# A change to a kernel

A Trainium2 kernel in Tile for eight cores. Each change is traced through the code before it is run; then its result is given, and at the end why.

## The reference

~~~python
import numpy as np
import jax
import jax.numpy as jnp
def _softmax(x, axis=-1):
    return jax.nn.softmax(x, axis=axis)
def _gelu(x):
    return jax.nn.gelu(x, approximate=True)
def _silu(x):
    return jax.nn.silu(x)
def _sigmoid(x):
    return jax.nn.sigmoid(x)
def _layernorm(x, axis=-1, eps=1e-05):
    m = jnp.mean(x, axis=axis, keepdims=True)
    v = jnp.var(x, axis=axis, keepdims=True)
    return (x - m) / jnp.sqrt(v + eps)
def _scatter_add(tgt, idx, src, axis=0):
    return tgt.at[idx].add(src)
def _segment_sum(src, seg, n):
    return jax.ops.segment_sum(src, seg, n)
kernel_name = 'mk_seq_preln_d1_jaxref_r4_a450f1'
def setup_float32(seed: int=0):
    np.random.seed(seed)
    _w = jnp.asarray
    def _L0_attn_setup():
        import jax, jax.numpy as jnp
        import numpy as np
        EPS = 1e-05
        def layer_norm(x, w, b):
            mu = jnp.mean(x, axis=-1, keepdims=True)
            var = jnp.var(x, axis=-1, keepdims=True)
            return (x - mu) / jnp.sqrt(var + EPS) * w + b
        key = jax.random.key(0)
        B, N, C = (4, 1024, 256)
        H = 16
        MW = 4 * C
        ks = jax.random.split(key, 8)
        s = 0.02
        return {'x': jax.random.normal(ks[0], (B, N, C), dtype=jnp.float32), 'ln1_w': jnp.ones((C,), jnp.float32), 'ln1_b': jnp.zeros((C,), jnp.float32), 'q_w': jax.random.normal(ks[1], (C, C), jnp.float32) * s, 'q_b': jnp.zeros((C,), jnp.float32), 'k_w': jax.random.normal(ks[2], (C, C), jnp.float32) * s, 'k_b': jnp.zeros((C,), jnp.float32), 'v_w': jax.random.normal(ks[3], (C, C), jnp.float32) * s, 'v_b': jnp.zeros((C,), jnp.float32), 'o_w': jax.random.normal(ks[4], (C, C), jnp.float32) * s, 'o_b': jnp.zeros((C,), jnp.float32), 'ln2_w': jnp.ones((C,), jnp.float32), 'ln2_b': jnp.zeros((C,), jnp.float32), 'fc_w': jax.random.normal(ks[5], (MW, C), jnp.float32) * s, 'fc_b': jnp.zeros((MW,), jnp.float32), 'proj_w': jax.random.normal(ks[6], (C, MW), jnp.float32) * s, 'proj_b': jnp.zeros((C,), jnp.float32)}
    _L0_attn_in = _L0_attn_setup()
    def _L0_ffn_setup():
        import jax, jax.numpy as jnp
        import numpy as np
        HIDDEN = 256
        INTER = 1024
        key = jax.random.key(0)
        k1, k2, k3, k4, k5 = jax.random.split(key, 5)
        hidden_states = jax.random.normal(k1, (4, 512, HIDDEN), dtype=jnp.float32)
        W1 = jax.random.normal(k2, (HIDDEN, INTER), dtype=jnp.float32) * (1.0 / np.sqrt(HIDDEN))
        b1 = jax.random.normal(k3, (INTER,), dtype=jnp.float32) * 0.02
        W2 = jax.random.normal(k4, (INTER, HIDDEN), dtype=jnp.float32) * (1.0 / np.sqrt(INTER))
        b2 = jax.random.normal(k5, (HIDDEN,), dtype=jnp.float32) * 0.02
        return {'hidden_states': hidden_states, 'W1': W1, 'b1': b1, 'W2': W2, 'b2': b2}
    _L0_ffn_in = _L0_ffn_setup()
    _d = {'L0_attn_x': _L0_attn_in['x'], 'L0_attn_ln1_w': _L0_attn_in['ln1_w'], 'L0_attn_ln1_b': _L0_attn_in['ln1_b'], 'L0_attn_q_w': _L0_attn_in['q_w'], 'L0_attn_q_b': _L0_attn_in['q_b'], 'L0_attn_k_w': _L0_attn_in['k_w'], 'L0_attn_k_b': _L0_attn_in['k_b'], 'L0_attn_v_w': _L0_attn_in['v_w'], 'L0_attn_v_b': _L0_attn_in['v_b'], 'L0_attn_o_w': _L0_attn_in['o_w'], 'L0_attn_o_b': _L0_attn_in['o_b'], 'L0_attn_ln2_w': _L0_attn_in['ln2_w'], 'L0_attn_ln2_b': _L0_attn_in['ln2_b'], 'L0_attn_fc_w': _L0_attn_in['fc_w'], 'L0_attn_fc_b': _L0_attn_in['fc_b'], 'L0_attn_proj_w': _L0_attn_in['proj_w'], 'L0_attn_proj_b': _L0_attn_in['proj_b'], 'L0_ffn_W1': _L0_ffn_in['W1'], 'L0_ffn_b1': _L0_ffn_in['b1'], 'L0_ffn_W2': _L0_ffn_in['W2'], 'L0_ffn_b2': _L0_ffn_in['b2']}
    _x0 = _d['L0_attn_x']
    _d['L0_attn_x'] = jax.random.normal(jax.random.fold_in(jax.random.key(0), 1), (8, 1024, 256), dtype=_x0.dtype)
    del _x0
    return _d
def reference_float32(L0_attn_x, L0_attn_ln1_w, L0_attn_ln1_b, L0_attn_q_w, L0_attn_q_b, L0_attn_k_w, L0_attn_k_b, L0_attn_v_w, L0_attn_v_b, L0_attn_o_w, L0_attn_o_b, L0_attn_ln2_w, L0_attn_ln2_b, L0_attn_fc_w, L0_attn_fc_b, L0_attn_proj_w, L0_attn_proj_b, L0_ffn_W1, L0_ffn_b1, L0_ffn_W2, L0_ffn_b2):
    def _L0_attn_ref(x, ln1_w, ln1_b, q_w, q_b, k_w, k_b, v_w, v_b, o_w, o_b, ln2_w, ln2_b, fc_w, fc_b, proj_w, proj_b):
        import jax, jax.numpy as jnp
        import numpy as np
        EPS = 1e-05
        def layer_norm(x, w, b):
            mu = jnp.mean(x, axis=-1, keepdims=True)
            var = jnp.var(x, axis=-1, keepdims=True)
            return (x - mu) / jnp.sqrt(var + EPS) * w + b
        B, N, C = x.shape
        H = 16
        D = C // H
        xn = layer_norm(x, ln1_w, ln1_b)
        q = (xn @ q_w.T + q_b).reshape(B, N, H, D).transpose(0, 2, 1, 3)
        k = (xn @ k_w.T + k_b).reshape(B, N, H, D).transpose(0, 2, 1, 3)
        v = (xn @ v_w.T + v_b).reshape(B, N, H, D).transpose(0, 2, 1, 3)
        q = jax.nn.elu(q) + 1.0
        k = jax.nn.elu(k) + 1.0
        kv = jnp.einsum('bhnd,bhne->bnde', k, v)
        qkv = jnp.einsum('bhnd,bnde->bhne', q, kv)
        k_sum = k.sum(axis=1)
        qk = jnp.einsum('bhnd,bnd->bhn', q, k_sum)
        attn = qkv / qk[..., None]
        attn = attn.transpose(0, 2, 1, 3).reshape(B, N, C)
        attn = attn @ o_w.T + o_b
        x = x + attn
        xn2 = layer_norm(x, ln2_w, ln2_b)
        h = jax.nn.gelu(xn2 @ fc_w.T + fc_b, approximate=False)
        x = x + (h @ proj_w.T + proj_b)
        return x
    def _L0_ffn_ref(hidden_states, W1, b1, W2, b2):
        import jax, jax.numpy as jnp
        import numpy as np
        HIDDEN = 256
        INTER = 1024
        h = jax.nn.relu(jnp.einsum('bsh,hi->bsi', hidden_states, W1) + b1)
        return jnp.einsum('bsi,ih->bsh', h, W2) + b2
    x = L0_attn_x
    x = x + _L0_attn_ref(_layernorm(x, axis=-1), L0_attn_ln1_w, L0_attn_ln1_b, L0_attn_q_w, L0_attn_q_b, L0_attn_k_w, L0_attn_k_b, L0_attn_v_w, L0_attn_v_b, L0_attn_o_w, L0_attn_o_b, L0_attn_ln2_w, L0_attn_ln2_b, L0_attn_fc_w, L0_attn_fc_b, L0_attn_proj_w, L0_attn_proj_b)
    x = x + _L0_ffn_ref(_layernorm(x, axis=-1), L0_ffn_W1, L0_ffn_b1, L0_ffn_W2, L0_ffn_b2)
    return x
_drawn_inputs = setup_float32
def setup_float32(seed=0):
    import zlib
    import numpy as np
    out = dict(_drawn_inputs(seed))
    spreads = {'L0_attn_ln1_w': (1.0, 0.6),
     'L0_attn_ln1_b': (0.0, 0.8),
     'L0_attn_q_b': (0.0, 2.0),
     'L0_attn_k_b': (0.0, 0.8),
     'L0_attn_v_b': (0.0, 0.8),
     'L0_attn_o_b': (0.0, 0.1),
     'L0_attn_ln2_w': (1.0, 0.6),
     'L0_attn_ln2_b': (0.0, 0.8),
     'L0_attn_fc_b': (0.0, 0.464),
     'L0_attn_proj_b': (0.0, 0.1)}
    factors = {'L0_attn_q_w': 8.0,
     'L0_attn_k_w': 8.0,
     'L0_attn_v_w': 4.232,
     'L0_attn_o_w': 4.007,
     'L0_ffn_b1': 8.0,
     'L0_ffn_b2': 6.186}
    for name, (base, spread) in spreads.items():
        noise = np.random.default_rng([zlib.crc32(name.encode()), seed]).standard_normal(out[name].shape)
        drawn = base * np.exp(spread * noise) if base else spread * noise
        out[name] = jnp.asarray(drawn.astype(out[name].dtype))
    for name, factor in factors.items():
        out[name] = (out[name] * factor).astype(out[name].dtype)
    return out
def setup_inputs():
    return {k: jnp.asarray(v).astype(jnp.bfloat16) for k, v in setup_float32(0).items()}
def reference(**inputs):
    out = reference_float32(**{k: v.astype(jnp.float32) for k, v in inputs.items()})
    return jax.tree.map(lambda v: v.astype(jnp.bfloat16), out)
~~~

## The kernel

This version passes the check below.

~~~python
from contextlib import ExitStack
import concourse.libnrt as L
from concourse import mybir
from concourse.masks import make_identity
ACT = mybir.ActivationFunctionType
ALU = mybir.AluOpType
BF = mybir.dt.bfloat16
F32 = mybir.dt.float32
ET = mybir.EngineType
EPS = 1e-5
NG = 4
def input_shard_spec():
    return {"L0_attn_x": (("core_a", "core_b", "hbm"), None, None)}
def kernel(tc, ins, outs):
    nc = tc.nc
    V, S, PL, PE, SY = nc.vector, nc.scalar, nc.gpsimd, nc.tensor, nc.sync
    x, out = ins["L0_attn_x"], outs[0]
    g = {k[3:]: v for k, v in ins.items()}
    outv = out[:, :, :].rearrange("r (p t) c -> p r t c", p=128)
    xv = x[0, :, :].rearrange("(p t) c -> p t c", p=128)
    scr = {n: [nc.dram_tensor(f"scr_{n}{i}", [256, 256], BF) for i in range(NG)] for n in "kqva"}
    def row(t):
        return t[:, :].rearrange("(p a) c -> p a c", a=2)
    def packs(t):
        return t[:, :].rearrange("(k u) (h d) -> (u h) k d", u=8, h=16)
    with ExitStack() as es:
        cp = es.enter_context(tc.sbuf_pool(name="const", bufs=1))
        wk = es.enter_context(tc.sbuf_pool(name="work", bufs=1))
        ps = es.enter_context(tc.psum_pool(name="psum", bufs=1))
        def psT(shape):
            return ps.tile(shape, BF, name="psT", tag="T", bufs=2)
        def psM(shape):
            return ps.tile(shape, F32, name="psM", tag="mm", bufs=4)
        def psA(shape):
            return ps.tile(shape, F32, name="psA", tag="acc", bufs=2)
        man = es.enter_context(tc.manual_schedule(engines={ET.PE, ET.SP, ET.Pool, ET.DVE, ET.Activation}))
        xg = [cp.tile([128, 2, 256], BF, name=f"x{i}") for i in range(NG)]
        raw = {}
        def load_x(i):
            SY.dma_start(out=xg[i][:], in_=xv[:, 2 * i : 2 * i + 2, :])
        def load_w(eng, name, key, a):
            t = cp.tile([128, a, g[key].shape[1]], BF, name=f"raw_{name}")
            eng.dma_start(out=t[:], in_=g[key][:, :].rearrange("(a p) c -> p a c", p=128))
            raw[name] = t
        rows = {}
        def load_rows(eng, name, keys):
            n = sum(g[k].shape[0] // 128 for k in keys)
            t = cp.tile([n, 128], BF, name=f"rows_{name}")
            r0 = 0
            for key in keys:
                m = g[key].shape[0] // 128
                eng.dma_start(out=t[r0 : r0 + m, :], in_=g[key][:].rearrange("(a c) -> a c", c=128))
                r0 += m
            rows[name] = t
        bro = {}
        def load_b(eng, key):
            t = cp.tile([128, 256], BF, name=f"b_{key}")
            eng.dma_start(out=t[:], in_=g[key][:].partition_broadcast(128))
            bro[key] = t
        kbt = cp.tile([128, 256], BF, name="kbt")
        qbt = cp.tile([128, 256], BF, name="qbt")
        qbr = cp.tile([1, 256], BF, name="qbr")
        V.memset(kbt[:], 1.0 / 128.0)
        V.memset(qbt[:], 1.0 / 128.0)
        kbx = cp.tile([1, 256], BF, name="kbx")
        load_x(0)
        load_w(S, "k", "attn_k_w", 2)
        load_x(1)
        load_w(S, "v", "attn_v_w", 2)
        load_x(2)
        load_w(S, "q", "attn_q_w", 2)
        load_x(3)
        load_rows(PL, "a", ("attn_ln1_w", "attn_ln1_b"))
        ident = cp.tile([128, 128], BF, name="ident")
        make_identity(nc, ident[:])
        PL.dma_start(out=kbx[:], in_=g["attn_k_b"][:].rearrange("(a c) -> a c", a=1))
        PL.dma_start(out=qbr[:], in_=g["attn_q_b"][:].rearrange("(a c) -> a c", a=1))
        load_b(SY, "attn_v_b")
        load_w(SY, "o", "attn_o_w", 2)
        load_rows(SY, "b", ("attn_ln2_w", "attn_ln2_b", "attn_fc_b", "ffn_b1"))
        load_b(SY, "attn_o_b")
        load_b(SY, "attn_proj_b")
        load_b(SY, "ffn_b2")
        load_w(SY, "fc", "attn_fc_w", 8)
        load_w(SY, "p", "attn_proj_w", 2)
        load_w(SY, "w1", "ffn_W1", 2)
        load_w(SY, "w2", "ffn_W2", 8)
        ones = cp.tile([128, 128], BF, name="ones")
        V.memset(ones[:], 1.0)
        nh = cp.tile([128, 2], F32, name="nh")
        V.memset(nh[:], -0.5)
        cbias = cp.tile([128, 1], F32, name="cbias")
        V.memset(cbias[:], -1.0)
        Kbd = [cp.tile([128, 32, 128], BF, name=f"Kbd{j}") for j in range(2)]
        Qbd = [cp.tile([128, 32, 128], BF, name=f"Qbd{j}") for j in range(2)]
        Va = [cp.tile([128, 32, 17], BF, name=f"Va{j}") for j in range(2)]
        for j in range(2):
            V.memset(Va[j][:, :, 16:17], 1.0)
        V.memset(Kbd[0][:].bitcast(F32), 0.0)
        PL.memset(Qbd[0][:].bitcast(F32), 0.0)
        def columns(name):
            n = rows[name].shape[0]
            t = cp.tile([128, n], F32, name=f"cols_{name}")
            p = psT([128, n])
            PE.transpose(p[:], rows[name][:], ident[0:n, 0:n])
            V.tensor_copy(out=t[:], in_=p[:])
            return t
        wT = {}
        def trans_small(name, eng):
            p = psT([128, 2, 256])
            for cc in range(2):
                for oc in range(2):
                    PE.transpose(p[:, cc, oc * 128 : oc * 128 + 128], raw[name][:, oc, cc * 128 : cc * 128 + 128], ident[:])
            t = cp.tile([128, 2, 256], BF, name=f"wT_{name}")
            if name == "q":
                for cc in range(2):
                    V.tensor_copy(out=t[:, cc, :].rearrange("p (d h) -> p h d", d=16), in_=p[:, cc, :].rearrange("p (h d) -> p h d", d=16))
            elif eng is S:
                S.activation(t[:], p[:], ACT.Copy)
            else:
                V.tensor_copy(out=t[:], in_=p[:])
            wT[name] = t
        def stats(src, tag, eps):
            mv = wk.tile([128, 2, 2], F32, name=f"mv{tag}")
            for t in range(2):
                st = wk.tile([128, 6], F32, name="st", tag="st", bufs=4)
                V.bn_stats(out=st[:], in_=src[:, t, :])
                V.bn_aggr(out=mv[:, t, :], in_=st[:])
            return mv, rstd(mv, tag, eps)
        def rstd(mv, tag, eps):
            ve = wk.tile([128, 2], F32, name=f"ve{tag}")
            V.tensor_scalar(ve[:], mv[:, :, 1], eps, None, ALU.add)
            r = wk.tile([128, 2], F32, name=f"r{tag}")
            PL.tensor_tensor(r[:], ve[:], nh[:], ALU.pow)
            return r
        def norm(eng, dst, src, mv, r):
            for t in range(2):
                eng.tensor_scalar(dst[:, t, :], src[:, t, :], mv[:, t, 0:1], r[:, t : t + 1], ALU.subtract, ALU.mult)
        def trans_z(z):
            p = psT([128, 2, 256])
            for cc in range(2):
                for t in range(2):
                    PE.transpose(p[:, cc, t * 128 : t * 128 + 128], z[:, t, cc * 128 : cc * 128 + 128], ident[:])
            return p
        def bc(t):
            return t[:].rearrange("p (a c) -> p a c", a=1).broadcast_to([128, 2, 256])
        mvr1 = [None] * NG
        za = [None] * NG
        xnT = [None] * NG
        tm = [{} for _ in range(NG)]
        at = [None] * NG
        y0b = [None] * NG
        xpb = [None] * NG
        def ln1_stats(i):
            mvr1[i] = stats(xg[i], f"a{i}", EPS * EPS / (1.0 + EPS))
        def ln1_norm(i):
            z = wk.tile([128, 2, 256], BF, name=f"z{i}", tag="za", bufs=3)
            norm(V, z, xg[i], *mvr1[i])
            za[i] = z
        def ln1_trans(i):
            p = trans_z(za[i])
            t = wk.tile([128, 2, 256], BF, name=f"xnT{i}", tag="xnT", bufs=2)
            S.activation(t[:, 0, :], p[:, 0, :], ACT.Identity, bias=ca[:, 2:3], scale=w1s[:, 0:1])
            V.tensor_scalar(t[:, 1, :], p[:, 1, :], w1s[:, 1:2], ca[:, 3:4], ALU.mult, ALU.add)
            xnT[i] = t
        def qkv(i, name):
            pp = psM([128, 2, 256])
            bt = {"k": kbt, "q": qbt, "v": None}[name]
            for t in range(2):
                for cc in range(2):
                    PE.matmul(pp[:, t, :], xnT[i][:, cc, t * 128 : t * 128 + 128], wT[name][:, cc, :], start=cc == 0, stop=bt is None and cc == 1)
                if bt is not None:
                    PE.matmul(pp[:, t, :], ones[:], bt[:], start=False, stop=True)
            r = wk.tile([128, 2, 256], BF, name=f"tm_{name}", tag=f"tm_{name}", bufs=4)
            if bt is not None:
                ek = wk.tile([128, 2, 256], BF, name="ek", tag="ek", bufs=2)
                S.activation(ek[:], pp[:], ACT.Exp, bias=cbias[:, 0:1])
                V.scalar_tensor_tensor(r[:], ek[:], 1.0, pp[:], ALU.min, ALU.max)
            else:
                V.tensor_tensor(r[:], pp[:], bc(bro["attn_v_b"]), ALU.add)
            PL.dma_start(out=row(scr[name][i]), in_=r[:])
        def regroup(i, name, eng=SY):
            sl = i % 2
            if name == "v":
                eng.dma_start(out=Va[sl][:, :, 0:16], in_=packs(scr["v"][i]))
                return
            dst = (Kbd if name == "k" else Qbd)[sl]
            src = scr[name][i][:, :].rearrange("(k u) (h d) -> u h k d", u=8, h=16)
            for u in range(8):
                eng.dma_start(out=dst[u * 16 : u * 16 + 16, :, u * 16 : u * 16 + 16], in_=src[u])
        def attn(i):
            sl = i % 2
            ao = wk.tile([128, 32, 16], BF, name="ao", tag="ao", bufs=2)
            kvs = []
            for hf in range(2):
                kvp = psM([128, 16, 17])
                for k in range(16):
                    PE.matmul(kvp[:, k, :], Kbd[sl][:, hf * 16 + k, :], Va[sl][:, hf * 16 + k, :], start=True, stop=True)
                t = wk.tile([128, 16, 17], BF, name="kvs", tag="kvs", bufs=2)
                S.activation(t[:], kvp[:], ACT.Copy)
                kvs.append(t)
            for hf in range(2):
                op = psM([128, 16, 17])
                for k in range(16):
                    PE.matmul(op[:, k, :], Qbd[sl][:, hf * 16 + k, :], kvs[hf][:, k, :], start=True, stop=True)
                rd = wk.tile([128, 16, 1], F32, name="rd", tag="rd", bufs=2)
                V.reciprocal(rd[:], op[:, :, 16:17])
                V.tensor_tensor(ao[:, hf * 16 : hf * 16 + 16, :], op[:, :, 0:16], rd[:].broadcast_to([128, 16, 16]), ALU.mult)
            PL.dma_start(out=packs(scr["a"][i]), in_=ao[:])
            t = wk.tile([128, 2, 256], BF, name="at", tag="at", bufs=2)
            PL.dma_start(out=t[:], in_=row(scr["a"][i]))
            at[i] = t
        def prep(i):
            mv = mvr1[i][0]
            r0 = rstd(mv, f"y{i}", EPS)
            y = wk.tile([128, 2, 256], BF, name="yy", tag="yy", bufs=2)
            norm(V, y, xg[i], mv, r0)
            yb = wk.tile([128, 2, 256], BF, name=f"y0b{i}")
            PL.tensor_tensor(yb[:], y[:], bc(bro["attn_o_b"]), ALU.add)
            y0b[i] = yb
            xp = wk.tile([128, 2, 256], BF, name=f"xpb{i}")
            PL.tensor_tensor(xp[:], xg[i][:], bc(bro["attn_proj_b"]), ALU.add)
            xpb[i] = xp
        xx = [None] * NG
        zb = [None] * NG
        z2T = [None] * NG
        hT = [None] * NG
        zc = [None] * NG
        x3b = [None] * NG
        z3T = [None] * NG
        fT = [None] * NG
        ot = [wk.tile([128, 2, 256], BF, name=f"ot{i}") for i in range(NG)]
        def o_stage(i):
            p = trans_z(at[i])
            aT = wk.tile([128, 2, 256], BF, name="aT", tag="aT", bufs=2)
            S.activation(aT[:], p[:], ACT.Copy)
            op = psA([128, 2, 256])
            for t in range(2):
                for j in range(2):
                    PE.matmul(op[:, t, :], aT[:, j, t * 128 : t * 128 + 128], wT["o"][:, j, :], start=j == 0, stop=j == 1)
            a = wk.tile([128, 2, 256], BF, name="x1", tag="x1", bufs=2)
            V.tensor_tensor(a[:], op[:], y0b[i][:], ALU.add)
            mv, r = stats(a, f"b{i}", EPS)
            z = wk.tile([128, 2, 256], BF, name="zb", tag="zb", bufs=2)
            norm(V, z, a, mv, r)
            zb[i] = z
            s = wk.tile([128, 2, 256], BF, name=f"xx{i}")
            PL.tensor_tensor(s[:], a[:], xpb[i][:], ALU.add)
            xx[i] = s
        def ln2_trans(i):
            p = trans_z(zb[i])
            t = wk.tile([128, 2, 256], BF, name="z2T", tag="z2T", bufs=2)
            S.activation(t[:, 0, :], p[:, 0, :], ACT.Identity, bias=b2c[:, 0:1], scale=w2c[:, 0:1])
            V.tensor_scalar(t[:, 1, :], p[:, 1, :], w2c[:, 1:2], b2c[:, 1:2], ALU.mult, ALU.add)
            z2T[i] = t
        def up(wt, zt, bias, func, tag):
            hdst = wk.tile([128, 8, 256], BF, name=tag, tag=tag, bufs=2)
            for hp in range(4):
                p = psM([128, 2, 256])
                for u in range(2):
                    hc = hp * 2 + u
                    for cc in range(2):
                        PE.matmul(p[:, u, :], wt[:, cc, hc * 128 : hc * 128 + 128], zt[:, cc, :], start=cc == 0, stop=cc == 1)
                for u in range(2):
                    hc = hp * 2 + u
                    S.activation(hdst[:, hc, :], p[:, u, :], func, bias=bias[:, hc : hc + 1])
            return hdst
        def down(wt, ht):
            p = psA([128, 2, 256])
            for t in range(2):
                for hc in range(8):
                    PE.matmul(p[:, t, :], ht[:, hc, t * 128 : t * 128 + 128], wt[:, hc, :], start=hc == 0, stop=hc == 7)
            return p
        def fc(i):
            hT[i] = up(fcT, z2T[i], fcb, ACT.Gelu, "hT")
        def proj(i):
            p = down(pT, hT[i])
            a = wk.tile([128, 2, 256], BF, name="x3", tag="x3", bufs=2)
            V.tensor_tensor(a[:], p[:], xx[i][:], ALU.add)
            mv, r = stats(a, f"c{i}", EPS)
            z = wk.tile([128, 2, 256], BF, name="zc", tag="zc", bufs=2)
            norm(V, z, a, mv, r)
            zc[i] = z
            s = wk.tile([128, 2, 256], BF, name=f"x3b{i}")
            PL.tensor_tensor(s[:], a[:], bc(bro["ffn_b2"]), ALU.add)
            x3b[i] = s
        def ln3_trans(i):
            p = trans_z(zc[i])
            t = wk.tile([128, 2, 256], BF, name="z3T", tag="z3T", bufs=2)
            V.tensor_copy(out=t[:], in_=p[:])
            z3T[i] = t
        def ffn1(i):
            fT[i] = up(raw["w1"], z3T[i], ffb, ACT.Relu, "fT")
        def ffn2(i):
            p = down(raw["w2"], fT[i])
            V.tensor_tensor(ot[i][:], p[:], x3b[i][:], ALU.add)
        ln1_stats(0)
        trans_small("k", S)
        ca = columns("a")
        w1s = cp.tile([128, 2], F32, name="w1s")
        V.tensor_scalar(w1s[:], ca[:, 0:2], (1.0 + EPS) ** -0.5, None, ALU.mult)
        ln1_norm(0)
        ln1_trans(0)
        V.tensor_tensor(kbt[0:1, :], kbt[0:1, :], kbx[:], ALU.add)
        qkv(0, "k")
        ln1_stats(1)
        trans_small("v", S)
        qkv(0, "v")
        trans_small("q", V)
        V.tensor_tensor(qbt[0:1, :].rearrange("p (d h) -> p d h", d=16), qbt[0:1, :].rearrange("p (d h) -> p d h", d=16), qbr[:].rearrange("p (h d) -> p d h", d=16), ALU.add)
        qkv(0, "q")
        regroup(0, "k")
        regroup(0, "v")
        regroup(0, "q")
        PL.memset(Kbd[1][:].bitcast(F32), 0.0)
        PL.memset(Qbd[1][:].bitcast(F32), 0.0)
        ln1_norm(1)
        ln1_trans(1)
        for n in "kvq":
            qkv(1, n)
            regroup(1, n)
        ln1_stats(2)
        ln1_norm(2)
        ln1_trans(2)
        for n in "kvq":
            qkv(2, n)
        ln1_stats(3)
        ln1_norm(3)
        ln1_trans(3)
        for n in "kvq":
            qkv(3, n)
        prep(0)
        trans_small("o", S)
        cb = columns("b")
        w2c, b2c, fcb, ffb = cb[:, 0:2], cb[:, 2:4], cb[:, 4:12], cb[:, 12:20]
        attn(0)
        fcT = cp.tile([128, 2, 1024], BF, name="fcT")
        for cc in range(2):
            p = psT([128, 8, 128])
            for hc in range(8):
                PE.transpose(p[:, hc, :], raw["fc"][:, hc, cc * 128 : cc * 128 + 128], ident[:])
            V.tensor_copy(out=fcT[:, cc, :], in_=p[:].rearrange("p a b -> p (a b)"))
        pT = cp.tile([128, 8, 256], BF, name="pT")
        for hh in range(2):
            p = psT([128, 4, 256])
            for hc in range(4):
                for cc in range(2):
                    PE.transpose(p[:, hc, cc * 128 : cc * 128 + 128], raw["p"][:, cc, (hh * 4 + hc) * 128 : (hh * 4 + hc) * 128 + 128], ident[:])
            S.activation(pT[:, hh * 4 : hh * 4 + 4, :], p[:], ACT.Copy)
        for n in "kvq":
            regroup(2, n)
        prep(1)
        o_stage(0)
        attn(1)
        ln2_trans(0)
        for n in "kvq":
            regroup(3, n)
        fc(0)
        prep(2)
        o_stage(1)
        proj(0)
        ln2_trans(1)
        prep(3)
        fc(1)
        attn(2)
        ln3_trans(0)
        ffn1(0)
        proj(1)
        o_stage(2)
        ffn2(0)
        ln2_trans(2)
        attn(3)
        ln3_trans(1)
        fc(2)
        ffn1(1)
        o_stage(3)
        proj(2)
        ln2_trans(3)
        fc(3)
        ln3_trans(2)
        ffn1(2)
        proj(3)
        ffn2(1)
        ffn2(2)
        ln3_trans(3)
        ffn1(3)
        ffn2(3)
        every = [cp.tile([128, 8, 2, 256], BF, name=f"every{i}") for i in range(NG)]
        with tc.collective(replica_groups=[list(range(8))], shared_outs=[e[:] for e in every], sems=NG) as cc:
            for arm in tc.SwitchCoreId([ET.Pool, ET.SP], n=128):
                rank = arm.logical % 8
                root = arm.logical - rank
                def phys(r):
                    return L.PhysicalAddress.from_phys(L.logical_to_physical_core_id(root + r, arm.node_id_4), node_id=arm.node_id_4)
                rp = phys(0)
                if rank == 0:
                    cc.wait_entry_barrier(synchronizes=[])
                    nm = sum(bin(L.get_dma_mask_from_physical(phys(r).phys, rp.phys)).count("1") for r in range(1, 8))
                    for i in range(NG):
                        SY.dma_start(out=outv[:, 0, 2 * i : 2 * i + 2, :], in_=ot[i][:])
                        cc.wait_inc(cc.sems[i], nm, acquire=[every[i][:]])
                        SY.dma_start(out=outv[:, 1:8, 2 * i : 2 * i + 2, :], in_=every[i][:, 1:8, :, :])
                else:
                    m = L.get_dma_mask_from_physical(arm.pa.phys, rp.phys)
                    for i in range(NG):
                        cc.remote_dma(every[i][:, rank, :, :], ot[i][:], remote_sem=cc.sems[i], pid=rp.pnc, routing_id=rp.rid, dma_engine_mask=m)
~~~

## The check

Each version is built for the chip and then run in the instruction-level simulator with its race detector on. The run must end, and the outputs must be finite and agree with the reference within bounds. A version can fail by a data race, a semaphore race, a deadlock, NaN or inf, wrong values, a read of memory that it has not written, or a refusal by the build. The simulator fills memory that was never written with NaN and refuses most reads of bytes that still belong to an earlier tile. Tile gives a tile its slot at its first write; tiles of one tag take their slots in the order in which the code first writes them, while other ready work may be reordered; a deadlock over slots is found when the kernel is built.

## Change 1, to the kernel above

~~~diff
--- before.py
+++ after.py
@@ -33,7 +33,7 @@
             return ps.tile(shape, F32, name="psM", tag="mm", bufs=4)
         def psA(shape):
             return ps.tile(shape, F32, name="psA", tag="acc", bufs=2)
-        man = es.enter_context(tc.manual_schedule(engines={ET.PE, ET.SP, ET.Pool, ET.DVE, ET.Activation}))
+        man = es.enter_context(tc.manual_schedule(engines={ET.SP, ET.Pool}))
         xg = [cp.tile([128, 2, 256], BF, name=f"x{i}") for i in range(NG)]
         raw = {}
         def load_x(i):
@@ -60,9 +60,10 @@
         kbt = cp.tile([128, 256], BF, name="kbt")
         qbt = cp.tile([128, 256], BF, name="qbt")
         qbr = cp.tile([1, 256], BF, name="qbr")
-        V.memset(kbt[:], 1.0 / 128.0)
-        V.memset(qbt[:], 1.0 / 128.0)
-        kbx = cp.tile([1, 256], BF, name="kbx")
+        V.memset(kbt[:], 0.0)
+        V.memset(qbt[:], 0.0)
+        V.memset(kbt[0:2, :], 1.0)
+        V.memset(qbt[0:2, :], 1.0)
         load_x(0)
         load_w(S, "k", "attn_k_w", 2)
         load_x(1)
@@ -73,7 +74,7 @@
         load_rows(PL, "a", ("attn_ln1_w", "attn_ln1_b"))
         ident = cp.tile([128, 128], BF, name="ident")
         make_identity(nc, ident[:])
-        PL.dma_start(out=kbx[:], in_=g["attn_k_b"][:].rearrange("(a c) -> a c", a=1))
+        PL.dma_start(out=kbt[0:1, :], in_=g["attn_k_b"][:].rearrange("(a c) -> a c", a=1))
         PL.dma_start(out=qbr[:], in_=g["attn_q_b"][:].rearrange("(a c) -> a c", a=1))
         load_b(SY, "attn_v_b")
         load_w(SY, "o", "attn_o_w", 2)
@@ -83,8 +84,6 @@
         load_b(SY, "ffn_b2")
         load_w(SY, "fc", "attn_fc_w", 8)
         load_w(SY, "p", "attn_proj_w", 2)
-        load_w(SY, "w1", "ffn_W1", 2)
-        load_w(SY, "w2", "ffn_W2", 8)
         ones = cp.tile([128, 128], BF, name="ones")
         V.memset(ones[:], 1.0)
         nh = cp.tile([128, 2], F32, name="nh")
@@ -301,33 +300,34 @@
         V.tensor_scalar(w1s[:], ca[:, 0:2], (1.0 + EPS) ** -0.5, None, ALU.mult)
         ln1_norm(0)
         ln1_trans(0)
-        V.tensor_tensor(kbt[0:1, :], kbt[0:1, :], kbx[:], ALU.add)
+        trans_small("v", S)
         qkv(0, "k")
-        ln1_stats(1)
-        trans_small("v", S)
         qkv(0, "v")
         trans_small("q", V)
-        V.tensor_tensor(qbt[0:1, :].rearrange("p (d h) -> p d h", d=16), qbt[0:1, :].rearrange("p (d h) -> p d h", d=16), qbr[:].rearrange("p (h d) -> p d h", d=16), ALU.add)
+        V.tensor_copy(out=qbt[0:1, :].rearrange("p (d h) -> p d h", d=16), in_=qbr[:].rearrange("p (h d) -> p d h", d=16))
         qkv(0, "q")
+        regroup(0, "v")
         regroup(0, "k")
-        regroup(0, "v")
         regroup(0, "q")
-        PL.memset(Kbd[1][:].bitcast(F32), 0.0)
-        PL.memset(Qbd[1][:].bitcast(F32), 0.0)
+        ln1_stats(1)
         ln1_norm(1)
         ln1_trans(1)
-        for n in "kvq":
+        PL.memset(Kbd[1][:].bitcast(F32), 0.0)
+        for n in "vkq":
             qkv(1, n)
             regroup(1, n)
+        PL.memset(Qbd[1][:].bitcast(F32), 0.0)
+        load_w(SY, "w1", "ffn_W1", 2)
+        load_w(SY, "w2", "ffn_W2", 8)
         ln1_stats(2)
         ln1_norm(2)
         ln1_trans(2)
-        for n in "kvq":
+        for n in "vkq":
             qkv(2, n)
         ln1_stats(3)
         ln1_norm(3)
         ln1_trans(3)
-        for n in "kvq":
+        for n in "vkq":
             qkv(3, n)
         prep(0)
         trans_small("o", S)
@@ -347,13 +347,13 @@
                 for cc in range(2):
                     PE.transpose(p[:, hc, cc * 128 : cc * 128 + 128], raw["p"][:, cc, (hh * 4 + hc) * 128 : (hh * 4 + hc) * 128 + 128], ident[:])
             S.activation(pT[:, hh * 4 : hh * 4 + 4, :], p[:], ACT.Copy)
-        for n in "kvq":
+        for n in "vkq":
             regroup(2, n)
         prep(1)
         o_stage(0)
         attn(1)
         ln2_trans(0)
-        for n in "kvq":
+        for n in "vkq":
             regroup(3, n)
         fc(0)
         prep(2)
~~~

### Trace

1. The diff, hunk by hunk.
 - `manual_schedule(engines={ET.SP, ET.Pool})`: PE, DVE and Activation leave the hand-ordered set.
 - `kbt`, `qbt` ([128, 256] BF): filled with 0.0, then rows 0:2 with 1.0. `kbx` is removed.
 - `PL.dma_start(out=kbt[0:1, :], ...)` replaces the load of `kbx`.
 - The loads of `raw_w1` and `raw_w2` leave the opening SP list and come after the group-1 block.
 - `trans_small("v", S)` moves before `qkv(0, "k")` (tag `T`). The `kbt` add goes. `ln1_stats(1)` moves down.
 - The `qbt` add becomes `V.tensor_copy` into row 0.
 - `regroup(0, ...)` runs as v, k, q.
 - `PL.memset(Kbd[1]...)` comes after `ln1_trans(1)`. `PL.memset(Qbd[1]...)` comes after the group-1 loop.
 - The letters `"kvq"` become `"vkq"` in the loops for groups 1, 2 and 3.

2. Schedule set: can slots now deadlock on PE, DVE or Activation? First writes within a tag keep code order. It is therefore enough that, in code order, each reused slot is released before its next first write.
 - `xnT` (2): `xnT[0]` is last read in `qkv(0, "q")`, before `ln1_trans(2)`.
 - `za` (3): `za[0]` is read in `ln1_trans(0)`, before `ln1_norm(3)`.
 - `T` (2): k, columns a, group-0 transposes, v, q; each tile is evacuated inside its own function.
 - `mm` (4): each tile is evacuated inside its own call.
 - `at` (2): `attn(2)` comes after `o_stage(0)`.
 - `hT` (2): `fc(2)` comes after `proj(0)`.
 - `fT` (2): `ffn1(2)` comes after `ffn2(0)`.
 The earliest unfinished instruction always has its inputs and its slot, and on Pool and SP it is at the head. No cycle closes.

3. Could a freed PE interleave the two groups in one bank? `pp` is [128, 2, 256] F32, 2048 bytes, so t=0 and t=1 share one bank, and `start=cc == 0` for t=1 clears the bank's bits. The Trainium skill says of PSUM that a second `first_mm` makes an open group's next matmul overwrite instead of add. Harm needs t=1, cc=0 to be issued between t=0, cc=0 and the later matmuls of t=0. Tile keeps same-bank TensorE instructions in queue order, but the printed lines do not show how the scheduler forms that queue. This stays a possible fault, not a certain one.

4. Key bias: does `ones.T @ kbt` still give bias + 1? Row 0 gets `attn_k_b` by DMA after both memsets, row 1 holds 1.0, and rows 2 to 127 hold 0.0. The column sum is bias + 1 + 0. Before the change it was 127/128 + (1/128 + bias), the same quantity. `Exp` with `cbias` = -1 then gives exp(k), and `ALU.min` 1, `ALU.max` pp gives elu(k) + 1. The DMA overwrites row 0 after the DVE memset on another engine; Tile records that write-after-write. The DMA is bf16 to bf16 from Pool, so no cast is involved. No remaining line names `kbx`. Closed.

5. Query bias: `V.tensor_copy(out=qbt[0:1, :].rearrange("p (d h) -> p d h", d=16), in_=qbr[:].rearrange("p (h d) -> p d h", d=16))` replaces the 1.0 of row 0 with the bias in (d h) order, as `wT["q"]` is permuted. Row 1 supplies the 1. Both operands start at partition 0 in SBUF. `qkv(0, "q")` follows it. Closed.

6. Moved loads: are `raw["w1"]` and `raw["w2"]` named and written before their reads? They are read inside `ffn1` and `ffn2`, first called at `ffn1(0)`, far below the new `load_w` lines. On SP they wait behind `regroup(1, ...)`, whose inputs are Pool stores issued earlier in code. That costs time but forms no cycle. SBUF use only shrinks, by `kbx`.

7. Group 0: `regroup(0, "v")` on SP waits for the store to `scr["v"][0]`, which Pool issues after the k store. Neither store depends on a regroup. `Kbd[0]` and `Qbd[0]` are zeroed before `regroup(0, "k")` and `regroup(0, "q")`. `mvr1[1]` is set by `ln1_stats(1)` just before `ln1_norm(1)`. Closed.

8. Group 1, `Kbd[1]`: the Pool memset precedes the loop. First trip n = "v": `Va[1][:, :, 0:16]` is filled, with column 16 already 1.0. Middle trip n = "k": eight DMAs write `dst[u*16 : u*16+16, :, u*16 : u*16+16]` into the zeroed `Kbd[1]`. Closed.

9. Group 1, `Qbd[1]`: last trip n = "q", `sl = 1 % 2 = 1`, so `dst = Qbd[1]`. For u = 0 the DMA fills rows 0 to 15, columns 0 to 15 of all 32 slices; for u = 7, rows 112 to 127, columns 112 to 127. Only after the loop comes `PL.memset(Qbd[1][:].bitcast(F32), 0.0)`, over all 128 × 32 × 128 elements. Does anything let the memset run first? Both write the same bytes. Tile orders them as the code does, so the Pool memset waits for the eight SP DMAs and then erases their blocks. No race arises. The Pool wait ends, because those DMAs need only the `scr["q"][1]` store that Pool issued earlier.

10. Is `Qbd[1]` refilled before its use? The next writer is `regroup(3, "q")`, placed after `attn(1)`; `regroup(2, ...)` has `sl = 0`. So `attn(1)` reads all zeros. It computes `PE.matmul(op[:, k, :], Qbd[1][:, hf * 16 + k, :], kvs[hf][:, k, :], start=True, stop=True)`. With finite `kvs`, all 17 columns of `op` are exactly 0, the denominator column 16 included. `V.reciprocal(rd[:], op[:, :, 16:17])` then takes 1/0, which is inf, and `op[:, :, 0:16]` times `rd` is 0 × inf = NaN in `ao`. It goes through `scr["a"][1]`, `at[1]` and `o_stage(1)` to `ot[1]`.

11. Remaining places: `regroup(2, ...)` writes the diagonal blocks of slot 0 again, over zeros kept elsewhere. `regroup(3, "q")` does the same in slot 1 after `attn(1)` has read it, and the late memset has left zeros there, so group 3 is sound. `Va`, the later loops with "vkq" and the collective use the same names and counts.

12. Weighing: the late zeroing of `Qbd[1]` is certain on every schedule, because the data order forces it. The bank interleaving of step 3 is only possible. No build refusal or slot cycle was found ahead of it. The forecast is an infinite reciprocal and NaN in `attn(1)`, from a zero denominator.

Verdict before the run: it produces NaN or inf (chance of passing: 2 in 100).

### Result

The version produced NaN or inf.

~~~text
concourse.bass_interp.WorkerFailure: Worker process crashed during simulation: 1 (exit code 1), 2 (exit code 1), 3 (exit code 1), 4 (exit code 1), 5 (exit code 1), 6 (exit code 1), 7 (exit code 1), 8 (exit code 1)
Worker 1 raised bass_rust.NonfiniteError: rd_720 has 32768 nonfinite elements, 100%
(The other workers' errors are in this exception's `raised`, and on stderr.)
~~~

## Trying a fix

Steps 9 and 10 found this fault. `rd_720` is the reciprocal tile of `attn(1)`; the message's 32768 likely counts its broadcast read, 128 × 16 × 16, and 100% fits an all-zero `Qbd[1]`. The memset must precede the group-1 loop.

~~~diff
--- before.py
+++ after.py
@@ -314,8 +314,8 @@
         ln1_trans(1)
         PL.memset(Kbd[1][:].bitcast(F32), 0.0)
+        PL.memset(Qbd[1][:].bitcast(F32), 0.0)
         for n in "vkq":
             qkv(1, n)
             regroup(1, n)
-        PL.memset(Qbd[1][:].bitcast(F32), 0.0)
         load_w(SY, "w1", "ffn_W1", 2)
         load_w(SY, "w2", "ffn_W2", 8)
~~~

With the memset ahead of the loop, `regroup(1, "q")` writes its eight blocks over zeros and `attn(1)` reads them. The memset waits for nothing that Pool issues later, so no cycle arises, and no space is added. What may remain hidden is the freed PE order of step 3, where a `start` for t=1 between the matmuls of t=0 would give wrong values. Queue order within a bank makes that unlikely. Chance of passing: 85 in 100.

The patched version passed the check.

The run confirms that zeroing `Qbd[1]` ahead of the group-1 loop removes the nonfinite `rd`; the patched version was not run on a chip. The patch cures the fault and gives up only the late place of that memset. "The memset must precede the group-1 loop" is too strict: it need only stand before `regroup(1, "q")`. The simulator follows the written-bits of PSUM, and its pass showed no wrong values from the bank order of step 3.

## Why change 1 failed

The deciding rule is Tile's write-after-write tracking: overlapping writes keep the order of the code, so a zero fill written after the block DMAs erases them without a race. Before the change, both slot-1 memsets stood ahead of the first `regroup(1, n)`, which protected these lines.

On a chip the fault does harm too (not run): the same order erases group 1's Q, so its attention is lost whatever the reciprocal of 0 returns. This is not an objection of the checker alone.

The trace in hindsight. Steps 9 and 10 decided the case and hold. Step 3 left open whether PE would interleave two groups in one bank and rested on the unseen scheduler; the patched version keeps the same schedule set and `qkv`, so that doubt did not come true in its simulator run; no run on a chip was made. The patched version likewise keeps the new `kbt` and `qbt` bias form, the moved `w1` and `w2` loads and the "vkq" order, in line with steps 4 to 8.

To carry over. When a zero fill of a block-diagonal buffer is moved, check that it still stands in code before the first write of the blocks: Tile keeps that order faithfully and raises no race when the fill erases them.
